# A change to a kernel

A Trainium2 kernel in Tile. Each change is traced through the code before it is run; then its result is given, and at the end why.

## The inputs

From the reference program:

~~~python
kernel_name = 'mk_recurrent_d1_jaxref_r2_9a3359'
_drawn_inputs = setup_inputs
def setup_inputs(seed: int=0):
    np.random.seed(seed)
    _w = jnp.asarray
    def _L0_attn_setup():
        import jax, jax.numpy as jnp
        import numpy as np
        D_MODEL = 512
        N_HEADS = 16
        D_K = D_MODEL // N_HEADS
        WINDOW = 256
        NEG_INF = -1e+30
        key = jax.random.key(seed)
        ks = jax.random.split(key, 9)
        d = D_MODEL
        scale = 0.02
        return {'x': jax.random.normal(ks[0], (1, 1024, d), dtype=jnp.float32), 'Wq': jax.random.normal(ks[1], (d, d), dtype=jnp.float32) * scale, 'bq': jax.random.normal(ks[2], (d,), dtype=jnp.float32) * scale, 'Wk': jax.random.normal(ks[3], (d, d), dtype=jnp.float32) * scale, 'bk': jax.random.normal(ks[4], (d,), dtype=jnp.float32) * scale, 'Wv': jax.random.normal(ks[5], (d, d), dtype=jnp.float32) * scale, 'bv': jax.random.normal(ks[6], (d,), dtype=jnp.float32) * scale, 'Wo': jax.random.normal(ks[7], (d, d), dtype=jnp.float32) * scale, 'bo': jax.random.normal(ks[8], (d,), dtype=jnp.float32) * scale}
    _L0_attn_in = _L0_attn_setup()
    def _L0_ffn_setup():
        import jax, jax.numpy as jnp
        import numpy as np
        MAX_VAL = 100.0
        key = jax.random.key(seed)
        k1, k2, k3 = jax.random.split(key, 3)
        B, S, D_IN, D_OUT = (4, 4096, 512, 512)
        x = jax.random.normal(k1, (B, S, D_IN), dtype=jnp.float32)
        weights = jax.random.normal(k2, (D_OUT, D_IN), dtype=jnp.float32)
        scale = jnp.ones((D_OUT,), dtype=jnp.float32)
        bias = jax.random.normal(k3, (D_OUT,), dtype=jnp.float32)
        return {'x': x, 'weights': weights, 'scale': scale, 'bias': bias}
    _L0_ffn_in = _L0_ffn_setup()
    _d = {'L0_attn_x': _L0_attn_in['x'], 'L0_attn_Wq': _L0_attn_in['Wq'], 'L0_attn_bq': _L0_attn_in['bq'], 'L0_attn_Wk': _L0_attn_in['Wk'], 'L0_attn_bk': _L0_attn_in['bk'], 'L0_attn_Wv': _L0_attn_in['Wv'], 'L0_attn_bv': _L0_attn_in['bv'], 'L0_attn_Wo': _L0_attn_in['Wo'], 'L0_attn_bo': _L0_attn_in['bo'], 'L0_ffn_weights': _L0_ffn_in['weights'], 'L0_ffn_scale': _L0_ffn_in['scale'], 'L0_ffn_bias': _L0_ffn_in['bias']}
    _x0 = _d['L0_attn_x']
    _d['L0_attn_x'] = jax.random.normal(jax.random.fold_in(jax.random.key(seed), 1), (8, 1024, 512), dtype=_x0.dtype)
    del _x0
    return _d
def setup_inputs(seed=0):
    import zlib
    import numpy as np
    out = dict(_drawn_inputs(seed))
    spreads = {'L0_ffn_scale': (1.0, 0.2)}
    factors = {'L0_attn_bq': 22.212, 'L0_attn_bk': 64.0, 'L0_ffn_bias': 3.253}
    for name, (base, spread) in spreads.items():
        noise = np.random.default_rng([zlib.crc32(name.encode()), seed]).standard_normal(out[name].shape)
        drawn = base * np.exp(spread * noise) if base else spread * noise
        out[name] = jnp.asarray(drawn.astype(out[name].dtype))
    for name, factor in factors.items():
        out[name] = (out[name] * factor).astype(out[name].dtype)
    return out
~~~

## The kernel

This version passes the check below.

~~~python
import math
from contextlib import ExitStack
import concourse.bass as bass
import concourse.tile as tile
from concourse import mybir
from concourse.masks import make_identity
from concourse._compat import with_exitstack
F32 = mybir.dt.float32
BF16 = mybir.dt.bfloat16
AF = mybir.ActivationFunctionType
ALU = mybir.AluOpType
AX = mybir.AxisListType
P = 128
B = 8
L = 1024
D = 512
H = 16
DK = D // H
WINDOW = 256
NT = L // P
NC = D // P
NH = P // DK
HALF = 512
EPS = 1e-5
MAX_VAL = 100.0
MASKED = -1e30
LOWEST = -3.0e38
SCALE = 1.0 / math.sqrt(DK)
NW = L // WINDOW
MT = P // NW
assert MT == 32 and DK == 32 and NW == 4
S_QUADS = [
    [(4, 0, 512)],
    [(5, 0, 512)],
    [(6, 0, 512)],
    [(7, 0, 512)],
    [(7, 512, 1024)],
    [(4, 512, 640), (6, 512, 896)],
    [(5, 512, 768), (1, 0, 256)],
    [(3, 0, 512)],
    [(0, 0, 128), (2, 0, 384)],
]
T_QUADS = [
    [(1, 0, 0)],
    [(1, 1, 0)],
    [(1, 2, 0)],
    [(1, 3, 0)],
    [(1, 4, 0)],
    [(1, 5, 128), (1, 7, 384)],
    [(1, 6, 256), (0, 2, 256)],
    [(0, 0, 0)],
    [(0, 1, 128), (0, 3, 384)],
]
NQ = len(T_QUADS)
assert NQ == len(S_QUADS)
FIRST = {1: 0, 0: 6}
LAST = {1: 6, 0: 8}
TOTAL = {1: 0, 0: 7}
@with_exitstack
def tile_gated_window_attention(
    ctx: ExitStack,
    tc: tile.TileContext,
    x: bass.AP,
    wq: bass.AP,
    bq: bass.AP,
    wk: bass.AP,
    bk: bass.AP,
    wv: bass.AP,
    bv: bass.AP,
    wo: bass.AP,
    bo: bass.AP,
    fw: bass.AP,
    fscale: bass.AP,
    fbias: bass.AP,
    out: bass.AP,
):
    nc = tc.nc
    PSUM = bass.MemoryType.PSUM
    def pool(name, bufs, **kw):
        return ctx.enter_context(tc.tile_pool(name=name, bufs=bufs, **kw))
    const = pool("const", 1)
    xpool = pool("xpool", 4)
    xres = pool("xres", 2)
    seq = pool("seq", 2)
    vpool = pool("vpool", 16)
    qk = pool("qk", 3)
    heads = pool("heads", 4)
    probs = pool("probs", 2)
    total = pool("total", 1)
    tmp = pool("tmp", 6)
    parts = pool("parts", 1)
    rows_p = pool("rows", 2)
    small = pool("small", 4)
    spill = pool("spill", 2, space=bass.MemoryType.DRAM)
    ps_q = pool("ps_q", 1, space=PSUM)
    ps_a = pool("ps_a", 2, space=PSUM)
    ps_t = pool("ps_t", 2, space=PSUM)
    def bank(name, dtype=F32, n=512):
        return ps_t.tile([P, n], dtype, tag="bank", name=name)
    def temp(name):
        return tmp.tile([P, D], F32, tag="tmp", name=name)
    def tokens(a, b, it):
        return a[b].rearrange("(w m) d -> m w d", w=NW)[it * MT : (it + 1) * MT]
    xt = {}
    def load_x(b, it):
        t = xpool.tile([P, D], F32, tag="x", name=f"x_{b}_{it}")
        nc.sync.dma_start(t, tokens(x, b, it))
        xt[b, it] = t
    for it in range(4):
        load_x(0, it)
    ident = const.tile([P, P], F32, name="ident")
    make_identity(nc, ident)
    identb = const.tile([P, P], BF16, name="identb")
    nc.vector.tensor_copy(identb, ident)
    neg_half = const.tile([P, 4], F32, name="neg_half")
    nc.gpsimd.memset(neg_half, -0.5)
    ones = const.tile([P, DK], F32, name="ones")
    nc.gpsimd.memset(ones, 1.0)
    neg1 = const.tile([P, P], BF16, name="neg1")
    nc.gpsimd.memset(neg1, -1.0)
    after = const.tile([P, P], BF16, name="after")
    place_of = const.tile([P, P], BF16, name="place_of")
    stage = const.tile([P, P], F32, name="stage")
    nc.gpsimd.memset(after, 0.0)
    nc.gpsimd.memset(stage, 0.0)
    for h in range(NH):
        nc.vector.tensor_copy(
            stage[h * MT : (h + 1) * MT, :].rearrange("r (m w) -> r m w", w=NW),
            ident[h * MT : (h + 1) * MT, h * MT : (h + 1) * MT].unsqueeze(2).to_broadcast([MT, MT, NW]),
        )
        rows = after[h * MT : (h + 1) * MT, :].rearrange("r (m w) -> r m w", w=NW)
        nc.gpsimd.affine_select(
            out=rows, in_=rows, compare_op=ALU.is_ge, fill=MASKED, base=0,
            pattern=[[-1, MT], [0, NW]], channel_multiplier=1,
        )
    nc.vector.tensor_copy(place_of, stage)
    bq_c = const.tile([P, NC], F32, name="bq_c")
    bk_c = const.tile([P, NC], F32, name="bk_c")
    bv_c = const.tile([P, NC], F32, name="bv_c")
    with nc.allow_non_contiguous_dma(reason="three 2 KiB bias vectors, once"):
        for t, src in ((bq_c, bq), (bk_c, bk), (bv_c, bv)):
            nc.scalar.dma_start(t, src.rearrange("(c p) -> p c", p=P))
    rows = {}
    for name, src in (("bo", bo), ("fscale", fscale), ("fbias", fbias)):
        t = const.tile([P, D], F32, name=f"{name}_r")
        nc.scalar.dma_start(t, src.partition_broadcast(P))
        rows[name] = t
    wT = {}
    copies = [0]
    def evacuate(dst, src):
        copies[0] += 1
        if copies[0] % 2:
            nc.vector.tensor_copy(dst, src)
        else:
            nc.scalar.copy(dst, src)
    staged = {}
    def fetch_weight(name, src, where, tag):
        st = where.tile([P, NC, D], F32, tag=tag, name=f"{name}_st")
        for half in range(2):
            nc.scalar.dma_start(
                st[:, half * 2 : half * 2 + 2, :],
                src[half * 2 * P : (half + 1) * 2 * P, :].rearrange("(o p) d -> p o d", p=P),
            )
        staged[name] = st
    def turn_weight(name):
        st = staged.pop(name)
        dst = const.tile([P, NC, D], BF16 if name == "fw" else F32, name=f"{name}T")
        for c in range(NC):
            ps = bank(f"{name}T_{c}")
            for o in range(NC):
                nc.tensor.transpose(
                    ps[:, o * P : (o + 1) * P], st[:, o, c * P : (c + 1) * P], ident
                )
            if name == "fw":
                sg = temp(f"sign_{c}")
                nc.vector.tensor_scalar(sg, ps, 0.0, 2.0, ALU.is_ge, ALU.mult)
                nc.vector.tensor_scalar(dst[:, c, :], sg, -1.0, None, ALU.add)
            elif name == "wo":
                nc.vector.tensor_scalar(dst[:, c, :], ps, 0.5, None, ALU.mult)
            else:
                evacuate(dst[:, c, :], ps)
        wT[name] = dst
    xnT = {}
    def norm_work(b, half):
        its = range(4 * half, 4 * half + 4)
        mv, rstd, xn = {}, {}, {}
        def stats(i, it):
            if i == 0:
                mv[0] = small.tile([P, 4, 2], F32, tag="mv", name=f"mv_{b}_{half}")
            st = small.tile([P, 6], F32, tag="st", name=f"st_{b}_{it}")
            nc.vector.bn_stats(st, xt[b, it])
            nc.vector.bn_aggr(mv[0][:, i, :], st)
        def scale():
            rstd[0] = small.tile([P, 4], F32, tag="rstd", name=f"rstd_{b}_{half}")
            nc.vector.tensor_scalar(rstd[0], mv[0][:, :, 1], EPS, None, ALU.add)
            nc.gpsimd.tensor_tensor(rstd[0], rstd[0], neg_half, ALU.pow)
        def normalise(i, it):
            xn[it] = temp(f"xn_{b}_{it}")
            nc.vector.tensor_scalar(
                xn[it], xt.pop((b, it)), mv[0][:, i, 0:1], rstd[0][:, i : i + 1],
                ALU.subtract, ALU.mult,
            )
        def turn(i, it):
            if (b, half) not in xnT:
                xnT[b, half] = seq.tile([P, NC, HALF], F32, tag="xnT", name=f"xnT_{b}_{half}")
            ps = bank(f"xnT_ps_{b}_{it}")
            x = xn.pop(it)
            for c in range(NC):
                nc.tensor.transpose(ps[:, c * P : (c + 1) * P], x[:, c * P : (c + 1) * P], ident)
            nc.scalar.copy(
                xnT[b, half][:, :, i * P : (i + 1) * P], ps.rearrange("p (c t) -> p c t", c=NC)
            )
        ahead = [(0, lambda i=i, it=it: stats(i, it)) for i, it in enumerate(its)]
        ahead.append((0, scale))
        then = [
            ((0, lambda i=i, it=it: normalise(i, it)), (0.5, lambda i=i, it=it: turn(i, it)))
            for i, it in enumerate(its)
        ]
        return ahead, then
    def xn_cols(b, it):
        return xnT[b, it // 4][:, :, (it % 4) * P : (it % 4 + 1) * P]
    vt, qt, kt, gd = {}, {}, {}, {}
    def product(name, pairs, cost, after):
        hold = []
        def chunk(i, n, pair):
            if i == 0:
                hold.append(bank(name))
            lhsT, rhs = pair()
            nc.tensor.matmul(hold[0], lhsT=lhsT, rhs=rhs, start=(i == 0), stop=(i == n - 1))
            if i == n - 1:
                after(hold[0])
        n = len(pairs)
        return [(cost, lambda i=i, pair=pair: chunk(i, n, pair)) for i, pair in enumerate(pairs)]
    def values_work(b, it):
        def after(ps):
            vt[b, it] = vpool.tile([P, D], F32, tag="v", name=f"v_{b}_{it}")
            nc.scalar.copy(vt[b, it], ps)
        return product(
            f"v_ps_{b}_{it}",
            [(lambda c=c: (xn_cols(b, it)[:, c, :], wT["wv"][:, c, :])) for c in range(NC)],
            0.86,
            after,
        )
    def heads_work(b, g, half, which):
        w, bias, into = {"q": ("wq", bq_c, qt), "k": ("wk", bk_c, kt)}[which]
        def after(ps):
            if (b, g) not in into:
                into[b, g] = qk.tile([P, L], F32, tag=which, name=f"{which}_{b}_{g}")
            nc.scalar.activation(
                into[b, g][:, half * HALF : (half + 1) * HALF], ps, AF.Identity,
                bias=bias[:, g : g + 1], scale=1.0,
            )
        return product(
            f"{which}_ps_{b}_{g}_{half}",
            [
                (lambda c=c: (wT[w][:, c, g * P : (g + 1) * P], xnT[b, half][:, c, :]))
                for c in range(NC)
            ],
            0.86,
            after,
        )
    def gate_work(b, it):
        part, y, t = {}, {}, {}
        def split(k):
            if k == 0:
                for i in range(3):
                    part[i] = parts.tile([P, NC, P], BF16, tag=f"x{i}", name=f"x{i}_{b}_{it}")
                part["rest"] = parts.tile([P, NC, P], F32, tag="rest", name=f"rest_{b}_{it}")
            src = xn_cols(b, it) if k == 0 else part["rest"]
            nc.vector.tensor_copy(part[k], src)
            nc.gpsimd.tensor_tensor(
                part["rest"] if k == 0 else part[2], src, part[k], ALU.subtract
            )
        def after(ps):
            y[0] = temp(f"y_{b}_{it}")
            nc.vector.tensor_tensor(y[0], ps, rows["fscale"], ALU.mult)
            nc.gpsimd.tensor_tensor(y[0], y[0], rows["fbias"], ALU.add)
        def squash():
            nc.vector.tensor_scalar(y[0], y[0], MAX_VAL, -MAX_VAL, ALU.min, ALU.max)
            t[0] = temp(f"t_{b}_{it}")
            nc.scalar.activation(t[0], y[0], AF.Tanh, scale=0.5)
        def finish():
            nc.vector.scalar_tensor_tensor(t[0], t[0], 1.0, y[0], ALU.add, ALU.mult)
            if b not in gd:
                gd[b] = spill.tile([NT, P, D], F32, tag="g", name=f"g_{b}")
            nc.sync.dma_start(gd[b][it], t[0])
        main = product(
            f"y_ps_{b}_{it}",
            [(lambda i=i, c=c: (part[i][:, c, :], wT["fw"][:, c, :])) for i in range(3) for c in range(NC)],
            0.22,
            after,
        )
        return [(0, lambda: split(0)), (0, lambda: split(1))], main, [(0, squash), (0, finish)]
    def gates_work(b, its):
        units = [gate_work(b, it) for it in its]
        work = []
        for i, (pre, main, post) in enumerate(units):
            if i == 0:
                work += [pre[0], (0.3, lambda: None), pre[1], (0.3, lambda: None)]
            behind = list(units[i - 1][2]) if i else []
            front = list(units[i + 1][0]) if i + 1 < len(units) else []
            for k, atom in enumerate(main):
                work.append(atom)
                if k == 3 and behind:
                    work.append(behind[0])
                if k == 9 and behind:
                    work.append(behind[1])
            work += front[:1] + [(0.3, lambda: None)] + front[1:] + [(0.3, lambda: None)]
        work += [(0.9, lambda: None), units[-1][2][0], (0.9, lambda: None), units[-1][2][1]]
        return work
    mt = const.tile([P, NT, P], BF16, name="mt")
    nc.gpsimd.memset(mt, 0.0)
    pm = const.tile([P, 2, NT, NH], F32, name="pm")
    nc.gpsimd.memset(pm, LOWEST)
    shift = {}
    def quad(name):
        return ps_q.tile([P, NH, 512], F32, tag="quad", name=name)
    def head_rows(h):
        return slice(h * DK, (h + 1) * DK)
    def maxima_quad(b, g, n):
        sc = quad(f"s_{b}_{g}_{n}")
        at = 0
        for i, lo, hi in S_QUADS[n]:
            own = lo <= i * P < hi
            w = hi - lo
            for h in range(NH):
                nc.tensor.matmul(
                    sc[:, h, at : at + w],
                    lhsT=qt[b, g][head_rows(h), i * P : (i + 1) * P],
                    rhs=kt[b, g][head_rows(h), lo:hi],
                    start=(at == 0),
                    stop=not own,
                    skip_group_check=True,
                )
            if own:
                for h in range(NH):
                    nc.tensor.matmul(
                        sc[:, h, at + w - P : at + w],
                        lhsT=place_of[head_rows(h), :],
                        rhs=after[head_rows(h), :],
                        start=False,
                        stop=True,
                        skip_group_check=True,
                    )
            at += w
        at = 0
        for i, lo, hi in S_QUADS[n]:
            w = hi - lo
            nc.vector.tensor_reduce(
                pm[:, 0 if lo == 0 else 1, i, :], sc[:, :, at : at + w], AX.X, ALU.max
            )
            at += w
    def shift_parts(half):
        its = slice(half * 4, half * 4 + 4)
        m = small.tile([P, 4, NH], F32, tag="m", name="m")
        nc.vector.tensor_tensor(m, pm[:, 0, its, :], pm[:, 1, its, :], ALU.max)
        piece = mt.rearrange("p i (h r) -> p i h r", h=NH)[:, its]
        nc.vector.tensor_copy(piece[:, :, :, 0], m)
        nc.vector.tensor_tensor(m, m, piece[:, :, :, 0], ALU.subtract)
        nc.vector.tensor_copy(piece[:, :, :, 1], m)
        nc.vector.tensor_tensor(piece[:, :, :, 2], m, piece[:, :, :, 1], ALU.subtract)
    def shift_rows(b, g, half):
        ps = bank(f"mT_ps_{b}_{g}_{half}", BF16)
        for i in range(4):
            nc.tensor.transpose(ps[:, i * P : (i + 1) * P], mt[:, half * 4 + i, :], identb)
        t = rows_p.tile([P, HALF], BF16, tag=f"shift{half}", name=f"shift_{b}_{g}_{half}")
        nc.scalar.copy(t, ps)
        shift[b, g, half] = t
    def segments(n):
        at, segs = 0, []
        for f, j, lo in T_QUADS[n]:
            segs.append((f, j, lo, HALF - lo, at))
            at += HALF - lo
        return segs, at
    pts = {}
    def probs_quad(b, g, n):
        segs, width = segments(n)
        sc = quad(f"t_{b}_{g}_{n}")
        for k, (f, j, lo, w, at) in enumerate(segs):
            q0 = f * HALF + lo
            for h in range(NH):
                nc.tensor.matmul(
                    sc[:, h, at : at + w],
                    lhsT=kt[b, g][head_rows(h), j * P : (j + 1) * P],
                    rhs=qt[b, g][head_rows(h), q0 : q0 + w],
                    start=(k == 0),
                    stop=False,
                    skip_group_check=True,
                )
        for f, j, lo, w, at in segs:
            if j * P >= f * HALF:
                for h in range(NH):
                    nc.tensor.matmul(
                        sc[:, h, at : at + P],
                        lhsT=after[head_rows(h), :],
                        rhs=place_of[head_rows(h), :],
                        start=False,
                        stop=False,
                        skip_group_check=True,
                    )
        for f, j, lo, w, at in segs:
            for h in range(NH):
                r = slice(h * DK, h * DK + 3)
                nc.tensor.matmul(
                    sc[:, h, at : at + w],
                    lhsT=neg1[r, :],
                    rhs=shift[b, g, f][r, lo : lo + w],
                    start=False,
                    stop=True,
                    skip_group_check=True,
                )
        into = [f for f in (0, 1) if TOTAL[f] == n]
        if into:
            pt = total.tile([P, NH, HALF], F32, tag=f"total{into[0]}", name=f"p_{b}_{g}_{n}")
        else:
            pt = probs.tile([P, NH, HALF], F32, tag="p", name=f"p_{b}_{g}_{n}")
        nc.scalar.activation(pt[:, :, :width], sc[:, :, :width], AF.Exp, scale=SCALE)
        pts[b, g, n] = pt
    av = {}
    aT = {}
    def attend_quad(b, g, n):
        segs, _ = segments(n)
        for k, (f, j, lo, w, at) in enumerate(segs):
            first = n == FIRST[f]
            if first:
                av[b, g, f] = ps_a.tile([P, HALF], F32, tag="av", name=f"av_{b}_{g}_{f}")
            for h in range(NH):
                nc.tensor.matmul(
                    av[b, g, f][head_rows(h), lo : lo + w],
                    lhsT=vt[b, j][:, g * P + h * DK : g * P + (h + 1) * DK],
                    rhs=pts[b, g, n][:, h, at : at + w],
                    start=first,
                    stop=(n == LAST[f] and all(s[0] != f for s in segs[k + 1 :])),
                    skip_group_check=True,
                )
    def add_probs(b, g, n):
        segs, _ = segments(n)
        for f, j, lo, w, at in segs:
            if n > TOTAL[f]:
                t = pts[b, g, TOTAL[f]][:, :, lo : lo + w]
                nc.gpsimd.tensor_tensor(t, t, pts[b, g, n][:, :, at : at + w], ALU.add)
        for f in (0, 1):
            if n == TOTAL[f]:
                for early in range(FIRST[f], n):
                    for f2, j, lo, w, at in segments(early)[0]:
                        if f2 == f:
                            t = pts[b, g, n][:, :, lo : lo + w]
                            nc.gpsimd.tensor_tensor(
                                t, t, pts[b, g, early][:, :, at : at + w], ALU.add
                            )
    inv = {}
    def sum_keys(b, g, f):
        ps = bank(f"sum_{b}_{g}_{f}")
        for h in range(NH):
            nc.tensor.matmul(
                ps[head_rows(h), :],
                lhsT=ones,
                rhs=pts[b, g, TOTAL[f]][:, h, :],
                start=True,
                stop=True,
                skip_group_check=True,
            )
        inv[b, g, f] = temp(f"r_{b}_{g}_{f}"), ps
    def invert(b, g, f, part):
        r, ps = inv[b, g, f]
        cols = slice(part * P, (part + 1) * P)
        nc.vector.reciprocal(r[:, cols], ps[:, cols])
    def normalise_heads(b, g, f):
        aT[b, g, f] = heads.tile([P, HALF], F32, tag=f"a{f}", name=f"aT_{b}_{g}_{f}")
        nc.vector.tensor_tensor(aT[b, g, f], av[b, g, f], inv[b, g, f][0], ALU.mult)
    back = {}
    def output_work(b, it):
        def fetch():
            g = xres.tile([P, D], F32, tag="gb", name=f"gb_{b}_{it}")
            nc.sync.dma_start(g, gd[b][it])
            xr = xres.tile([P, D], F32, tag="xb", name=f"xb_{b}_{it}")
            nc.sync.dma_start(xr, tokens(x, b, it))
            back[it] = g, xr
        def after(ps):
            gb, xr = back.pop(it)
            s = temp(f"s_{b}_{it}")
            nc.vector.tensor_tensor(s, ps, rows["bo"], ALU.add)
            nc.gpsimd.tensor_tensor(s, s, gb, ALU.mult)
            nc.gpsimd.tensor_tensor(s, s, xr, ALU.add)
            nc.sync.dma_start(tokens(out, b, it), s)
        main = product(
            f"o_ps_{b}_{it}",
            [
                (lambda g=g: (aT[b, g, it // 4][:, (it % 4) * P : (it % 4 + 1) * P], wT["wo"][:, g, :]))
                for g in range(NC)
            ],
            0.86,
            after,
        )
        return (0, fetch), main
    def outputs_work(b, its):
        units = [output_work(b, it) for it in its]
        work = [units[0][0]]
        for i, (_, main) in enumerate(units):
            if i + 1 < len(units):
                work.append(units[i + 1][0])
            work += main
        return work
    def loads(b, its):
        return [(0, lambda it=it: load_x(b, it)) for it in its]
    def mix(main, light):
        out, n = [], len(main)
        for i, atom in enumerate(main):
            lo, hi = i * len(light) // n, (i + 1) * len(light) // n
            out += light[lo:hi]
            out.append(atom)
        return out
    def flat(pairs):
        return [atom for pair in pairs for atom in pair]
    def qk_half(b, g, half):
        return heads_work(b, g, half, "q") + heads_work(b, g, half, "k")
    def beside(b, g):
        more = b + 1 < B
        if g == 0:
            work = qk_half(b, 2, 0) + qk_half(b, 2, 1)
            if b > 0:
                work = work[:8] + outputs_work(b - 1, (4, 5, 6, 7)) + work[8:]
                work += outputs_work(b - 1, (0, 1, 2, 3))
            else:
                work += gates_work(b, range(4))
            return work
        gates = list(range(4 if b == 0 else 0, NT))
        if not more:
            return {1: qk_half(b, 3, 0) + qk_half(b, 3, 1) + gates_work(b, gates[:2]),
                    2: gates_work(b, gates[2:5]), 3: gates_work(b, gates[5:])}[g]
        if g == 1:
            ahead, then = norm_work(b + 1, 0)
            first = [it for it in gates if it < 4]
            work = loads(b + 1, range(4)) + qk_half(b, 3, 0)
            work = mix(work + (gates_work(b, first) if first else []), ahead)
            rest = qk_half(b, 3, 1) + gates_work(b, [it for it in gates if it >= 4])
            return work + mix(rest, flat(then) + loads(b + 1, range(4, 8)))
        if g == 2:
            ahead, then = norm_work(b + 1, 1)
            v = [values_work(b + 1, it) for it in range(4)]
            work = v[0] + v[1] + qk_half(b + 1, 0, 0)
            return ahead + mix(work, flat(then)) + qk_half(b + 1, 0, 1) + v[2] + v[3]
        work = qk_half(b + 1, 1, 0) + qk_half(b + 1, 1, 1)
        for it in range(4, NT):
            work += values_work(b + 1, it)
        return work
    class Beside:
        def __init__(self, work):
            self.work = list(work)
            self.cost = sum(c for c, _ in self.work)
            self.spent = 0.0
        def fill(self, share):
            while self.work and self.spent + self.work[0][0] / 2 <= share * self.cost + 1e-9:
                c, fn = self.work.pop(0)
                self.spent += c
                fn()
        def finish(self):
            self.fill(2.0)
    ctx.enter_context(tc.manual_schedule())
    fetch_weight("wk", wk, probs, "p")
    fetch_weight("wq", wq, probs, "p")
    fetch_weight("wv", wv, total, "total1")
    fetch_weight("fw", fw, total, "total0")
    for half in range(2):
        ahead, then = norm_work(0, half)
        for _, fn in ahead + flat(then):
            fn()
        if half == 0:
            for it in range(4, NT):
                load_x(0, it)
            turn_weight("wk")
    turn_weight("wq")
    fetch_weight("wo", wo, probs, "p")
    for _, fn in heads_work(0, 0, 0, "k") + heads_work(0, 0, 1, "q"):
        fn()
    start = heads_work(0, 0, 1, "k") + heads_work(0, 0, 0, "q")
    start += [(1.8, lambda: turn_weight("wv"))]
    for it in range(NT):
        start += values_work(0, it)
        if it == 3:
            start += [(1.8, lambda: turn_weight("fw"))]
    start += qk_half(0, 1, 0) + qk_half(0, 1, 1)
    start += [(1.8, lambda: turn_weight("wo"))]
    start = Beside(start)
    for n in range(NQ):
        maxima_quad(0, 0, n)
        start.fill((n + 1) / NQ)
        if n == 6:
            shift_parts(1)
        if n == 7:
            shift_rows(0, 0, 1)
    shift_parts(0)
    start.finish()
    bvb = probs.tile([P, NC, P], F32, tag="p", name="bvb")
    nc.vector.tensor_copy(bvb, bv_c.unsqueeze(2).to_broadcast([P, NC, P]))
    ps = bank("bo_ps")
    for c in range(NC):
        nc.tensor.matmul(
            ps, lhsT=bvb[:, c, :], rhs=wT["wo"][:, c, :], start=(c == 0), stop=(c == NC - 1)
        )
    nc.vector.scalar_tensor_tensor(rows["bo"], rows["bo"], 0.5, ps, ALU.mult, ALU.add)
    steps = [(b, g, n) for b in range(B) for g in range(NC) for n in range(NQ)]
    side = None
    for s in range(len(steps) + 2):
        b, g, n = steps[s] if s < len(steps) else (B, 0, s - len(steps))
        live = s < len(steps)
        nxt = None if not live else (b, g + 1) if g + 1 < NC else (b + 1, 0)
        if nxt is not None and nxt[0] == B:
            nxt = None
        old = None if (b, g) == (0, 0) else (b, g - 1) if g else (b - 1, NC - 1)
        if live and n == 0:
            side = Beside(beside(b, g))
        if live:
            probs_quad(b, g, n)
        if n == LAST[1] + 2:
            sum_keys(b, g, 1)
            ending = (b, g, 1)
        elif n == 1 and old is not None:
            sum_keys(*old, 0)
            ending = (*old, 0)
        else:
            ending = None
        if n == 0 and live:
            shift_rows(b, g, 0)
        if n == LAST[1] + 1 and nxt is not None:
            shift_rows(*nxt, 1)
        if 0 < s <= len(steps):
            attend_quad(*steps[s - 1])
            add_probs(*steps[s - 1])
        if ending:
            invert(*ending, 0)
            invert(*ending, 1)
        if live:
            side.fill((n + 0.31) / NQ)
        if nxt is not None:
            maxima_quad(*nxt, n)
        if ending:
            invert(*ending, 2)
            invert(*ending, 3)
            normalise_heads(*ending)
        if nxt is not None and n == 6:
            shift_parts(1)
        if nxt is not None and n == 8:
            shift_parts(0)
        if live:
            if n == NQ - 1:
                side.finish()
            else:
                side.fill((n + 1) / NQ)
        if s >= len(steps):
            for _, fn in outputs_work(B - 1, (4, 5, 6, 7) if n == 0 else (0, 1, 2, 3)):
                fn()
_INS = [
    "L0_attn_x",
    "L0_attn_Wq",
    "L0_attn_bq",
    "L0_attn_Wk",
    "L0_attn_bk",
    "L0_attn_Wv",
    "L0_attn_bv",
    "L0_attn_Wo",
    "L0_attn_bo",
    "L0_ffn_weights",
    "L0_ffn_scale",
    "L0_ffn_bias",
]
_OUTS = [((B, L, D), "float32")]
def kernel(**inputs):
    import numpy as _np
    import concourse.bacc as _bacc
    import concourse.tile as _tile
    from concourse import mybir as _mybir
    from concourse.bass_utils import run_bass_kernel_spmd as _run
    nc = _bacc.Bacc("TRN2", target_bir_lowering=False, num_devices=1)
    arrays, args = {}, []
    for name in _INS:
        a = _np.ascontiguousarray(inputs[name])
        arrays[f"in_{name}_dram"] = a
        args.append(
            nc.dram_tensor(
                f"in_{name}_dram", a.shape, _mybir.dt.from_np(a.dtype), kind="ExternalInput"
            ).ap()
        )
    for i, (shape, dtype) in enumerate(_OUTS):
        dt = _mybir.dt.from_np(_np.dtype(dtype))
        args.append(nc.dram_tensor(f"out_{i}_dram", shape, dt, kind="ExternalOutput").ap())
    with _tile.TileContext(nc) as tc:
        tile_gated_window_attention(tc, *args)
    r = _run(nc, [arrays], core_ids=[0])
    got = tuple(r.results[0][f"out_{i}_dram"] for i in range(len(_OUTS)))
    return got[0]
~~~

## The check

Each version is built for the chip and then run in the instruction-level simulator with its race detector on. The run must end, and the outputs must be finite and agree with the reference within bounds. A version can fail by a data race, a semaphore race, a deadlock, NaN or inf, wrong values, a read of memory that it has not written, or a refusal by the build. The simulator fills memory that was never written with NaN and refuses most reads of bytes that still belong to an earlier tile. Tile gives a tile its slot at its first write; tiles of one tag take their slots in the order in which the code first writes them, while other ready work may be reordered; a deadlock over slots is found when the kernel is built. The race detector takes semaphore waits and drains, with what follows from them, as order. Queue order serves between TensorE's matmuls and transposes, except in the row-tile case below; on another engine it does not order a compute instruction's write after an earlier compute instruction's read, whatever the distance. It also counts as data races, when nothing orders them, two engines on one PSUM bank and 32-partition quadrant, reads included; two matmuls from different row tiles of one tiling mode into one bank and quadrant; and two Pool instructions in which different Q7 cores both read or both write the same 16 partitions, the cores being counted from each operand's start partition. A wait on an engine's compute instruction covers its earlier compute instructions. Most reads of SBUF or PSUM bytes last written under another tensor's name are refused, padding included.

## Change 1, to the kernel above

~~~diff
--- before.py
+++ after.py
@@ -183,7 +183,7 @@
     xnT = {}
     def norm_work(b, half):
         its = range(4 * half, 4 * half + 4)
-        mv, rstd, xn = {}, {}, {}
+        mv, rstd, shift_by, xn = {}, {}, {}, {}
         def stats(i, it):
             if i == 0:
                 mv[0] = small.tile([P, 4, 2], F32, tag="mv", name=f"mv_{b}_{half}")
@@ -194,11 +194,14 @@
             rstd[0] = small.tile([P, 4], F32, tag="rstd", name=f"rstd_{b}_{half}")
             nc.vector.tensor_scalar(rstd[0], mv[0][:, :, 1], EPS, None, ALU.add)
             nc.gpsimd.tensor_tensor(rstd[0], rstd[0], neg_half, ALU.pow)
+            shift_by[0] = small.tile([P, 4], F32, tag="nmr", name=f"nmr_{b}_{half}")
+            nc.gpsimd.tensor_tensor(shift_by[0], mv[0][:, :, 0], rstd[0], ALU.mult)
+            nc.gpsimd.tensor_scalar(shift_by[0], shift_by[0], -1.0, None, ALU.mult)
         def normalise(i, it):
             xn[it] = temp(f"xn_{b}_{it}")
-            nc.vector.tensor_scalar(
-                xn[it], xt.pop((b, it)), mv[0][:, i, 0:1], rstd[0][:, i : i + 1],
-                ALU.subtract, ALU.mult,
+            nc.scalar.activation(
+                xn[it], xt.pop((b, it)), AF.Identity,
+                bias=shift_by[0][:, i : i + 1], scale=rstd[0][:, i : i + 1],
             )
         def turn(i, it):
             if (b, half) not in xnT:
@@ -210,13 +213,12 @@
             nc.scalar.copy(
                 xnT[b, half][:, :, i * P : (i + 1) * P], ps.rearrange("p (c t) -> p c t", c=NC)
             )
-        ahead = [(0, lambda i=i, it=it: stats(i, it)) for i, it in enumerate(its)]
-        ahead.append((0, scale))
-        then = [
-            ((0, lambda i=i, it=it: normalise(i, it)), (0.5, lambda i=i, it=it: turn(i, it)))
-            for i, it in enumerate(its)
-        ]
-        return ahead, then
+        return (
+            [lambda i=i, it=it: stats(i, it) for i, it in enumerate(its)],
+            scale,
+            [lambda i=i, it=it: normalise(i, it) for i, it in enumerate(its)],
+            [lambda i=i, it=it: turn(i, it) for i, it in enumerate(its)],
+        )
     def xn_cols(b, it):
         return xnT[b, it // 4][:, :, (it % 4) * P : (it % 4 + 1) * P]
     vt, qt, kt, gd = {}, {}, {}, {}
@@ -264,10 +266,10 @@
         def split(k):
             if k == 0:
                 for i in range(3):
-                    part[i] = parts.tile([P, NC, P], BF16, tag=f"x{i}", name=f"x{i}_{b}_{it}")
+                    part[i] = parts.tile([P, NC, P], BF16, tag=f"x{i}", name=f"x{i}_{b}_{it}", bufs=2)
                 part["rest"] = parts.tile([P, NC, P], F32, tag="rest", name=f"rest_{b}_{it}")
             src = xn_cols(b, it) if k == 0 else part["rest"]
-            nc.vector.tensor_copy(part[k], src)
+            nc.scalar.copy(part[k], src)
             nc.gpsimd.tensor_tensor(
                 part["rest"] if k == 0 else part[2], src, part[k], ALU.subtract
             )
@@ -275,8 +277,8 @@
             y[0] = temp(f"y_{b}_{it}")
             nc.vector.tensor_tensor(y[0], ps, rows["fscale"], ALU.mult)
             nc.gpsimd.tensor_tensor(y[0], y[0], rows["fbias"], ALU.add)
+            nc.gpsimd.tensor_scalar(y[0], y[0], MAX_VAL, -MAX_VAL, ALU.min, ALU.max)
         def squash():
-            nc.vector.tensor_scalar(y[0], y[0], MAX_VAL, -MAX_VAL, ALU.min, ALU.max)
             t[0] = temp(f"t_{b}_{it}")
             nc.scalar.activation(t[0], y[0], AF.Tanh, scale=0.5)
         def finish():
@@ -290,24 +292,7 @@
             0.22,
             after,
         )
-        return [(0, lambda: split(0)), (0, lambda: split(1))], main, [(0, squash), (0, finish)]
-    def gates_work(b, its):
-        units = [gate_work(b, it) for it in its]
-        work = []
-        for i, (pre, main, post) in enumerate(units):
-            if i == 0:
-                work += [pre[0], (0.3, lambda: None), pre[1], (0.3, lambda: None)]
-            behind = list(units[i - 1][2]) if i else []
-            front = list(units[i + 1][0]) if i + 1 < len(units) else []
-            for k, atom in enumerate(main):
-                work.append(atom)
-                if k == 3 and behind:
-                    work.append(behind[0])
-                if k == 9 and behind:
-                    work.append(behind[1])
-            work += front[:1] + [(0.3, lambda: None)] + front[1:] + [(0.3, lambda: None)]
-        work += [(0.9, lambda: None), units[-1][2][0], (0.9, lambda: None), units[-1][2][1]]
-        return work
+        return lambda: split(0), lambda: split(1), main, squash, finish
     mt = const.tile([P, NT, P], BF16, name="mt")
     nc.gpsimd.memset(mt, 0.0)
     pm = const.tile([P, 2, NT, NH], F32, name="pm")
@@ -492,58 +477,101 @@
             0.86,
             after,
         )
-        return (0, fetch), main
-    def outputs_work(b, its):
-        units = [output_work(b, it) for it in its]
-        work = [units[0][0]]
-        for i, (_, main) in enumerate(units):
-            if i + 1 < len(units):
-                work.append(units[i + 1][0])
-            work += main
-        return work
-    def loads(b, its):
-        return [(0, lambda it=it: load_x(b, it)) for it in its]
-    def mix(main, light):
-        out, n = [], len(main)
-        for i, atom in enumerate(main):
-            lo, hi = i * len(light) // n, (i + 1) * len(light) // n
-            out += light[lo:hi]
-            out.append(atom)
-        return out
-    def flat(pairs):
-        return [atom for pair in pairs for atom in pair]
-    def qk_half(b, g, half):
-        return heads_work(b, g, half, "q") + heads_work(b, g, half, "k")
+        return fetch, main
+    class Block:
+        def __init__(self, at, main):
+            self.at, self.main, self.head, self.tail = at, main, [], []
+        def work(self):
+            return [(0, fn) for fn in self.head] + self.main + self.tail
+    blocks = []
+    def plan(b, g):
+        at, more = (b, g), b + 1 < B
+        def near(i, by):
+            return blocks[min(max(i + by, 0), len(blocks) - 1)]
+        def qk(bb, gg, half):
+            for which in "qk":
+                blocks.append(Block(at, heads_work(bb, gg, half, which)))
+        def v(it):
+            blocks.append(Block(at, values_work(b + 1, it)))
+        def o(it):
+            fetch, main = output_work(b - 1, it)
+            blocks.append(Block(at, main))
+            blocks[-2].head.append(fetch)
+        def gate(bb, it):
+            pre0, pre1, main, squash, finish = gate_work(bb, it)
+            blocks.append(Block(at, main))
+            i = len(blocks) - 1
+            near(i, -3).head.append(pre0)
+            near(i, -1).head.append(pre1)
+            later.append((i + 2, squash))
+            later.append((i + 4, finish))
+        def norm(half, i):
+            stats, scale, normalise, turn = norm_work(b + 1, half)
+            for k in range(4):
+                near(i, -5 + k // 2).head.append(stats[k])
+            near(i, -3).head.append(scale)
+            for k in range(4):
+                near(i, -1 + k // 2).head.append(normalise[k])
+                near(i, k // 2).tail.append((0.5, turn[k]))
+        n0 = len(blocks)
+        if g == 0:
+            qk(b, 2, 0)
+            if b > 0:
+                for it in (4, 5, 6, 7):
+                    o(it)
+            else:
+                gate(b, 0)
+                gate(b, 1)
+            qk(b, 2, 1)
+            if b > 0:
+                for it in (0, 1, 2, 3):
+                    o(it)
+            else:
+                gate(b, 2)
+                gate(b, 3)
+            if more:
+                for it in range(4):
+                    blocks[-4 + it].head.append(lambda it=it: load_x(b + 1, it))
+        elif g == 1:
+            qk(b, 3, 0)
+            gate(b, 4)
+            qk(b, 3, 1)
+            gate(b, 5)
+            if more:
+                norm(0, n0 + 3)
+                gate(b, 6)
+                v(0)
+                gate(b, 7)
+                v(1)
+                for it in range(4, NT):
+                    blocks[n0 + 5].tail.append((0, lambda it=it: load_x(b + 1, it)))
+        elif not more:
+            gate(b, g + 4)
+        elif g == 2:
+            v(2)
+            qk(b + 1, 0, 0)
+            v(3)
+            qk(b + 1, 0, 1)
+            v(4)
+            v(5)
+            norm(1, n0 + 2)
+        else:
+            for half in range(2):
+                qk(b + 1, 1, half)
+                gate(b + 1, 2 * half)
+                v(6 + half)
+                gate(b + 1, 2 * half + 1)
+    later = []
+    for b in range(B):
+        for g in range(NC):
+            plan(b, g)
+    for i, fn in later:
+        if i < len(blocks):
+            blocks[i].head.append(fn)
+        else:
+            blocks[-1].tail.append((0, fn))
     def beside(b, g):
-        more = b + 1 < B
-        if g == 0:
-            work = qk_half(b, 2, 0) + qk_half(b, 2, 1)
-            if b > 0:
-                work = work[:8] + outputs_work(b - 1, (4, 5, 6, 7)) + work[8:]
-                work += outputs_work(b - 1, (0, 1, 2, 3))
-            else:
-                work += gates_work(b, range(4))
-            return work
-        gates = list(range(4 if b == 0 else 0, NT))
-        if not more:
-            return {1: qk_half(b, 3, 0) + qk_half(b, 3, 1) + gates_work(b, gates[:2]),
-                    2: gates_work(b, gates[2:5]), 3: gates_work(b, gates[5:])}[g]
-        if g == 1:
-            ahead, then = norm_work(b + 1, 0)
-            first = [it for it in gates if it < 4]
-            work = loads(b + 1, range(4)) + qk_half(b, 3, 0)
-            work = mix(work + (gates_work(b, first) if first else []), ahead)
-            rest = qk_half(b, 3, 1) + gates_work(b, [it for it in gates if it >= 4])
-            return work + mix(rest, flat(then) + loads(b + 1, range(4, 8)))
-        if g == 2:
-            ahead, then = norm_work(b + 1, 1)
-            v = [values_work(b + 1, it) for it in range(4)]
-            work = v[0] + v[1] + qk_half(b + 1, 0, 0)
-            return ahead + mix(work, flat(then)) + qk_half(b + 1, 0, 1) + v[2] + v[3]
-        work = qk_half(b + 1, 1, 0) + qk_half(b + 1, 1, 1)
-        for it in range(4, NT):
-            work += values_work(b + 1, it)
-        return work
+        return [atom for block in blocks if block.at == (b, g) for atom in block.work()]
     class Beside:
         def __init__(self, work):
             self.work = list(work)
@@ -562,9 +590,12 @@
     fetch_weight("wv", wv, total, "total1")
     fetch_weight("fw", fw, total, "total0")
     for half in range(2):
-        ahead, then = norm_work(0, half)
-        for _, fn in ahead + flat(then):
+        stats, scale, normalise, turn = norm_work(0, half)
+        for fn in stats + [scale]:
             fn()
+        for k in range(4):
+            normalise[k]()
+            turn[k]()
         if half == 0:
             for it in range(4, NT):
                 load_x(0, it)
@@ -579,7 +610,8 @@
         start += values_work(0, it)
         if it == 3:
             start += [(1.8, lambda: turn_weight("fw"))]
-    start += qk_half(0, 1, 0) + qk_half(0, 1, 1)
+    for half in range(2):
+        start += heads_work(0, 1, half, "q") + heads_work(0, 1, half, "k")
     start += [(1.8, lambda: turn_weight("wo"))]
     start = Beside(start)
     for n in range(NQ):
@@ -620,9 +652,9 @@
             ending = (*old, 0)
         else:
             ending = None
-        if n == 0 and live:
+        if n == 1 and live:
             shift_rows(b, g, 0)
-        if n == LAST[1] + 1 and nxt is not None:
+        if n == 8 and nxt is not None:
             shift_rows(*nxt, 1)
         if 0 < s <= len(steps):
             attend_quad(*steps[s - 1])
@@ -631,7 +663,7 @@
             invert(*ending, 0)
             invert(*ending, 1)
         if live:
-            side.fill((n + 0.31) / NQ)
+            side.fill((n + 0.27) / NQ)
         if nxt is not None:
             maxima_quad(*nxt, n)
         if ending:
@@ -648,8 +680,14 @@
             else:
                 side.fill((n + 1) / NQ)
         if s >= len(steps):
-            for _, fn in outputs_work(B - 1, (4, 5, 6, 7) if n == 0 else (0, 1, 2, 3)):
-                fn()
+            units = [output_work(B - 1, it) for it in ((4, 5, 6, 7) if n == 0 else (0, 1, 2, 3))]
+            for i, (fetch, main) in enumerate(units):
+                if i == 0:
+                    fetch()
+                if i < 3:
+                    units[i + 1][0]()
+                for _, fn in main:
+                    fn()
 _INS = [
     "L0_attn_x",
     "L0_attn_Wq",
~~~

### Trace

**Step 1. The hunks.**
- `norm_work`: adds `shift_by` (`small`, tag `nmr`, [P,4] F32) through two Pool ops. `normalise` moves to ScalarE with pointer bias and scale. Four pieces are returned.
- `gate_work.split`: tags `x0..x2` get `bufs=2`, and the copy moves to ScalarE. `rest` keeps its line.
- `after`/`squash`: the clamp moves to Pool. `gates_work` is dropped.
- `Block`/`plan`/`near`/`later` replace the work lists of `beside`. This places `pre0`, `pre1`, `squash`, `finish`, loads, norms and fetches.
- Prologue: norms are called from the new return value, and group 1's q/k in a loop.
- Main loop: `shift_rows(b, g, 0)` moves from `n == 0` to `n == 1`, and `shift_rows(*nxt, 1)` from 7 to 8. The fill share goes from 0.31 to 0.27.
- Final outputs: fetches run one unit ahead.

**Step 2. `shift_by`.** `scale` writes `rstd`, then `shift_by[0] = mean * rstd`, then negates it, all before `normalise` reads it. (x − mean)·rstd equals rstd·x − mean·rstd. The Trainium skill's ScalarE page allows per-partition pointer operands for both scale and bias. The operands are in SBUF, which Pool may access, and each Q7 core keeps to its own 16 partitions. The values are right.

**Step 3. `normalise` and the x slots.** Four loads of b+1 are issued in the last four blocks of g=0, into `xpool` with 4 slots. Statistics for `norm(0, n0 + 3)` go to `near(i, -5)` and `near(i, -4)`, which are blocks n0−2 and n0−1. Are the x tiles loaded by then? Block n0−2 is `blocks[-2]` of the previous group. Its head holds `load_x` of it=2 first, and stats 0 and 1 are appended later. Loads 0 and 1 were in blocks −4 and −3. Stats 2 and 3 go in block n0−1 after load 3. Every `xt` key exists. The second four loads sit in the tail of n0+5, after the normalisations at n0+2 and n0+3. This closes.

**Step 4. Gate splits, first trip.** For b=0, g=0, `qk(0,2,0)` appends blocks 0 and 1, and `gate(0,0)` appends block 2. With i=2:
- `near(i, -3)` clips to block 0 and receives pre0 of gate 0;
- `near(i, -1)` is block 1 and receives pre1 of gate 0.

`gate(0,1)` is block 3:
- `near(i, -3)` is block 0, pre0 of gate 1;
- `near(i, -1)` is block 2, pre1 of gate 1.

So block 0's head is [split(0) of gate 0, split(0) of gate 1], and split(1) of gate 0 comes only in block 1.

What do two split(0) calls in a row need? The x tags have two slots each, which suffices. The other tile is `part["rest"] = parts.tile([P, NC, P], F32, tag="rest", ...)`, in `parts = pool("parts", 1)`: one slot, with no `bufs` on this line.

**Step 5. Does the single slot of `rest` close a cycle?** In code order on Pool:
1. gate 0 split(0) subtracts into rest_0_0, which takes the slot;
2. gate 1 split(0) subtracts into rest_0_1, its first write, which needs the slot;
3. gate 0 split(1) computes `part[2] = rest - part[1]`, the last reader of rest_0_0.

The slot is freed only when operation 3 is done. Operation 3 stands behind operation 2 on the same queue, and the Trainium skill's PSUM page calls the GpSimd queue strict FIFO. Operation 2 waits for operation 3, and operation 3 cannot start before operation 2. In the code's order this is a cycle. The kernel enters `tc.manual_schedule()` before these calls. Its body is not printed, so that it keeps code order is the natural reading and not a printed fact.

**Step 6. Middle and later trips of the same overlap.** Gates 2 and 3 of b=0 are blocks 6 and 7. Their pre0 go to blocks 3 and 4 and their pre1 to blocks 5 and 6. Gate 3's `rest` is first written in block 4, before gate 2's last read in block 5. In g=1, gate 5 is n0+5 (pre0 n0+2, pre1 n0+4) and gate 6 is n0+6 (pre0 n0+3): again one is written inside the other's life. Neighbouring gate blocks always overlap by one. In the earlier version `gates_work` put a unit's two splits together after the preceding unit's main work, so only one `rest` lived at a time.

**Step 7. Bank slots where `shift_rows` moved.** `ps_t` has two banks under tag `bank`; `quad` takes four and `av` two, which fills PSUM. At `n == 8`, `sum_keys(b, g, 1)` takes a bank held until `invert(..., 3)`. `shift_rows(*nxt, 1)` then takes one. Can a product be open there as well?

For b=0, g=1 the costs are six products at 3.44, four gates at 2.64 and four turns at 0.5, in all 33.2. After `fill(8/9)` the limit is 29.511. The running total before gate 7 is 27.12. Its eleventh chunk starts at 29.32, and 29.43 passes; its twelfth gives 29.54 + 0.11 = 29.65 and stops. Gate 7's product is therefore open, `sum` holds the second bank, and the shift transposes want a third.

The product ends later on TensorE. The sum ends with `invert` 2 and 3, behind maxima reductions whose matmuls stand behind those transposes. In code order this is a second slot cycle. For b=0, g=0 the limit is 21.618, and gate 2's last chunk (21.57) just fits, so that group escapes.

**Step 8. Shift values.** Half 1 of `mt` is written at n=6 and read at n=8. Half 0 is written at n=8 and read at n=1 of the next group, before quad 6 first uses f=0. The next write of half 0 is at n=8. Nothing stale is read.

**Step 9. Clamp, gate copies and outputs.** The Pool clamp acts on an SBUF `y[0]`. `nc.scalar.copy(part[k], src)` rounds to BF16 in SBUF, and the residual is still taken from that rounded part. The last outputs keep two `gb` and two `xb` slots: unit i+1 is fetched before unit i's main work, so two units live at once. These close.

**Step 10. Weighing.** Values and operand rules hold up. The first fault met is the one-slot `rest` tag, in the first block of the first side list, with the bank cycle in the next group behind it. Both rest on code order being kept within an engine. A scheduler free to pass the blocked instruction could dissolve them, which is the remaining doubt. The forecast is a slot deadlock found at the build.

Verdict before the run: it deadlocks (chance of passing: 12 in 100).

### Result

The version deadlocked.

~~~text
DeadlockException: Deadlock detected!
Tile rest_0_1_682 (needed by I-684, InstTensorTensor from kernel.py::273) is waiting for a slot of tag 'rest' of pool 'parts' (bufs=1); all of that tag's slots are held by rest_0_0_676.
If the tiles on a line above must be live at the same time, raise bufs= for their tag or give some of them another tag.
  line 725, in kernel: with _tile.TileContext(nc) as tc:
~~~

## Trying a fix

Steps 4 and 5: `rest_0_1_682`, needed by I-684 at line 273, waits for the `bufs=1` slot held by `rest_0_0_676`. `pre0` must follow the preceding gate's `pre1`. The patch also separates step 7's shift transposes from sums and puts `finish` ahead of `normalise` for `tmp`.

~~~diff
--- before.py
+++ after.py
@@ -502,5 +502,5 @@
             blocks.append(Block(at, main))
             i = len(blocks) - 1
-            near(i, -3).head.append(pre0)
+            near(i, -2).tail.append((0, pre0))
             near(i, -1).head.append(pre1)
             later.append((i + 2, squash))
@@ -568,5 +568,5 @@
     for i, fn in later:
         if i < len(blocks):
-            blocks[i].head.append(fn)
+            blocks[i].head.insert(0, fn)
         else:
             blocks[-1].tail.append((0, fn))
@@ -653,7 +653,7 @@
         else:
             ending = None
-        if n == 1 and live:
+        if n == 2 and live:
             shift_rows(b, g, 0)
-        if n == 8 and nxt is not None:
+        if n == 7 and nxt is not None:
             shift_rows(*nxt, 1)
         if 0 < s <= len(steps):
~~~

Adjacent gates now give `pre1` of one, then `pre0` of the next, so one `rest` lives; a third `x0` comes after the first gate's matmuls. No SBUF is added. Shift transposes at 2 and 7 meet at most one open product, never a sum. Counted in code order, `tmp` peaks at six of six tiles, at gate 7 beside the reciprocal tile. That tight count and an untested Pool clamp are the remaining risks, so a pass is likely but not certain. Chance of passing: 80 in 100.

The patched version passed the check.

The run confirms that the slot deadlock is gone; the patched version was not run on a chip. For the check the patch cures the fault. "`pre0` must follow" holds only while `rest` keeps one slot. The first split gives up some lead, and the next group's half-1 shift returns to `n == 7`. The first edit also stops gate 7's `x0` from preceding gate 5's matmuls. No run tested the shift or `insert(0, fn)` edits alone.

## Why change 1 failed

A tile's first write waits for a free slot of its tag. If the op that would free it stands behind that write on one engine, and that engine is held to code order, as under `tc.manual_schedule()`, neither can run. The `rest` line already had one slot in the kernel above. There `gates_work` issued one unit's two splits together, after the preceding unit's main work.

On a chip. The build stops while the instructions are being ordered, so no program exists and nothing reaches a chip.

The trace in hindsight. Steps 4 and 5 decided it. Step 6's blocks recount, and so do step 7's sums: 33.2, 29.511, 27.12, 21.618.

Step 5 rested on the body of `manual_schedule`, which is not printed. The result settles that doubt only so far: the build did not pass the blocked Pool instruction.

Step 7's bank cycle was not reached by any run. By the code it is likely real. The patched version calls `shift_rows` at `n` of 2 and 7, where no sum holds a bank, so its pass does not show whether the cycle would have been met.

Step 4's two slots for the `x` tags suffice for two gates. In group 1, gates 5, 6 and 7 are blocks n0+5, n0+6 and n0+8, and `near(i, -3)` put gate 7's first split into gate 5's head, a third `x0` before gate 5's matmuls. No run reached this point.

To carry over. When a schedule change moves the two halves of a unit to different offsets, write out the calls of adjacent units in order, and for every tile alive between the halves, or until the unit's matmuls, compare the units alive at once with that tag's slots, including the tag whose `bufs` was not raised.
